# A change to a kernel

A Trainium2 kernel in raw Bass. Each change is traced through the code before it is run; then its result is given, and at the end why.

## The inputs

From the reference program:

~~~python
kernel_name = 'mk_dlrm_tower_d1_rec_r8_170c80'
~~~

The reference program's inputs, by name, type and shape:

~~~text
r_dense_t: float32 [512, 256]
ids: int32 [512, 26]
tbl_0: float32 [1250, 64]
tbl_1: float32 [12500, 64]
tbl_2: float32 [125000, 64]
tbl_3: float32 [12500, 64]
tbl_4: float32 [1250, 64]
tbl_5: float32 [1000, 64]
tbl_6: float32 [12500, 64]
tbl_7: float32 [1250, 64]
tbl_8: float32 [12500, 64]
tbl_9: float32 [125000, 64]
tbl_10: float32 [1000, 64]
tbl_11: float32 [1000, 64]
tbl_12: float32 [1250, 64]
tbl_13: float32 [12500, 64]
tbl_14: float32 [12500, 64]
tbl_15: float32 [12500, 64]
tbl_16: float32 [12500, 64]
tbl_17: float32 [1000, 64]
tbl_18: float32 [1000, 64]
tbl_19: float32 [1250, 64]
tbl_20: float32 [1000, 64]
tbl_21: float32 [125000, 64]
tbl_22: float32 [1000, 64]
tbl_23: float32 [1250, 64]
tbl_24: float32 [1000, 64]
tbl_25: float32 [1000, 64]
W_top1: float32 [768, 512]
b_top1: float32 [512]
W_top2: float32 [512, 256]
b_top2: float32 [256]
W_top3: float32 [256, 1]
L0_rec_Wd: float32 [128, 256]
L0_rec_gd: float32 [128]
L0_rec_bd: float32 [128]
L0_rec_Ws: float32 [128, 64]
L0_rec_gs: float32 [128]
L0_rec_bs: float32 [128]
L0_rec_Wsi: float32 [32, 26]
L0_rec_gsi: float32 [32]
L0_rec_bsi: float32 [32]
L0_rec_Wl: float32 [512, 528]
L0_rec_gl: float32 [512]
L0_rec_bl: float32 [512]
~~~

## The kernel

This version passes the check below. Parts that the changes do not touch are left out, as marked.

~~~python
from contextlib import ExitStack
import concourse.bass as bass
from concourse import mybir
F32 = mybir.dt.float32
I32 = mybir.dt.int32
ALU = mybir.AluOpType
ACT = mybir.ActivationFunctionType
AX = mybir.AxisListType.X
P = 128
BATCH, NSP, DSP = 512, 26, 64
E, PROJ = 128, 32
FLIN, FOUT = 512, 384
DENSE, H1, H2 = 256, 512, 256
EPS = 1e-5
BLOCKS, BU, HS, US = 4, 4, 64, 16
UNITS = BLOCKS * BU
BS = 2 * HS
SLOTS = HS * NSP // P
ALL_SLOTS = BLOCKS * SLOTS
NEW = ((0, 4), (4, 7), (7, 10), (10, 13))
SPAN = 6
KD, KZ, K1, K2 = DENSE // P, FOUT // P, H1 // P, H2 // P
COLS = PROJ + 1
CW = 5
FIRST = [max(1, CW * q) for q in range(7)]
ROWS = [PROJ + 1 - i for i in FIRST]
BASE = [0] + [PROJ + 2 + sum(ROWS[1:q]) for q in range(1, 7)]
KL = BASE[6] + ROWS[6]
EXTRA = PROJ
LAST = BLOCKS - 1
LINEAR = BU + 2
PS = BS // 2
EARLY, ALL = (9, 9, 10), FLIN // P * CW
FIRST_IDS = 2 * NEW[0][1]
NA = PROJ + 2
GQ = 8
WIDTHS = (KD * E, E, P, SLOTS * PROJ, SLOTS * SPAN, 1, PROJ, CW * PROJ, CW, 1, CW, 1, CW, 1,
          K1 + 2 * K2 + 2 * KZ)
SMALL = [sum(WIDTHS[:n]) for n in range(len(WIDTHS) + 1)]
def first_sample(c):
    return P * c // NSP
def pieces(j):
    out = []
    for c in range(SLOTS):
        lo = max(US * j, first_sample(c))
        hi = min(US * j + US - 1, (P * c + P - 1) // NSP)
        if lo <= hi:
            out.append((c, lo, hi + 1))
    return out
def tower(nc, table, ids, small, rows, bs_rows, dense, wl, w1, w2, out):
    with ExitStack() as ctx:
        def sb(name, shape, dt=F32):
            return ctx.enter_context(nc.sbuf_tensor(name, shape, dt))
        def ps(name):
            return ctx.enter_context(nc.psum_tensor(name, [P, 512], F32))
        def sem(name):
            return ctx.enter_context(nc.semaphore(name))
        ids_sb = sb("ids_sb", [P, 4 * ALL_SLOTS], I32)
        first_ids = ids_sb[:, 0:2 * FIRST_IDS].rearrange("p (a n) -> p a n", a=2)
        more_ids = ids_sb[:, 2 * FIRST_IDS:].rearrange("p (a n) -> p a n", a=2)
        row_id = sb("row_id", [P, 2 * ALL_SLOTS], I32)
        small_sb = sb("small_sb", [P, SMALL[-1]])
        (wd_f, ws_sb, eye_sb, wsi_f, mask_f, sel_sb, one_i, one_j, at_x, g_i, g_j, b_i, b_j, one_row, cols_sb) = (
            small_sb[:, lo:hi] for lo, hi in zip(SMALL[:-1], SMALL[1:]))
        wd_sb = wd_f.rearrange("p (k e) -> p k e", k=KD)
        b1_c = cols_sb[:, 0:K1]
        b2_c = cols_sb[:, K1:K1 + K2]
        w3_c = cols_sb[:, K1 + K2:K1 + 2 * K2]
        gl_c = cols_sb[:, K1 + 2 * K2:K1 + 2 * K2 + KZ]
        bl_c = cols_sb[:, K1 + 2 * K2 + KZ:K1 + 2 * K2 + 2 * KZ]
        rows_sb = sb("rows_sb", [P, 3 * E])
        gs_b, gd_b, bd_b = (rows_sb[:, n * E:(n + 1) * E] for n in range(3))
        bs_sb = sb("bs_sb", [1, E + H2])
        part = sb("part", [1, BS])
        eps_c = sb("eps_c", [P, 1])
        first_root = sb("first_root", [P, 1])
        ones2 = sb("ones2", [P, 2])
        ones_sb = sb("ones_sb", [P, P])
        ws_mean = sb("ws_mean", [P, 1])
        ws_c = sb("ws_c", [P, E])
        ws_g = sb("ws_g", [P, E])
        wsT = sb("wsT", [E, P])
        gram = sb("gram", [P, P])
        wsi_sum = sb("wsi_sum", [P, SLOTS])
        wsi_c = sb("wsi_c", [P, SLOTS, PROJ])
        wsi_x = sb("wsi_x", [P, SLOTS, SPAN, PROJ])
        wsum = sb("wsum", [1, PROJ])
        bias = sb("bias", [P, PROJ])
        B = sb("B", [P, 2, US * PROJ])
        dense_sb = sb("dense_sb", [P, KD, BATCH])
        wl_sb = sb("wl_sb", [P, CW, FLIN])
        wl_g = sb("wl_g", [P, CW, FLIN])
        gg = sb("gg", [P, CW])
        wl_sum = sb("wl_sum", [P, CW])
        wl_off = sb("wl_off", [P, CW])
        mstat = sb("mstat", [P, 6])
        mmv = sb("mmv", [P, 2])
        m_off = sb("m_off", [P, 1])
        dj = sb("dj", [P, CW, PROJ])
        am = sb("am", [P, CW, NA])
        w1_sb = sb("w1_sb", [P, KZ + KD, H1])
        w1_g = sb("w1_g", [P, KZ, H1])
        b1_z = sb("b1_z", [P, K1])
        w2_sb = sb("w2_sb", [P, K1, H2])
        xstat = sb("xstat", [P, 4, 6])
        xmv = sb("xmv", [P, 4, 2])
        xsd = sb("xsd", [P, 4])
        xr = sb("xr", [P, 4])
        xn = sb("xn", [P, 4, E])
        xT = sb("xT", [P, BATCH])
        g_sb = sb("g_sb", [P, ALL_SLOTS, P])
        sT = sb("sT", [P, 2, 4 * P])
        prod = sb("prod", [P, 4 * P])
        qA = sb("qA", [P, 8])
        sdA = sb("sdA", [P, 8])
        rA = sb("rA", [P, 8])
        U = sb("U", [P, 2, US * PROJ])
        sqB = sb("sqB", [P, 2, US * PROJ])
        ssB = sb("ssB", [P, 2, US])
        sdB = sb("sdB", [P, 2, US])
        rB = sb("rB", [P, 2, US])
        T = sb("T", [P, 2, 2, US, 2 + PROJ])
        Zs = sb("Zs", [PROJ, 2, 2, 7 * CW, PS])
        Zt = sb("Zt", [P, BLOCKS, 2, CW, PS])
        zT = sb("zT", [P, KZ * BS])
        z_sq = sb("z_sq", [P, FLIN // P * BS])
        zsd = sb("zsd", [P, BS])
        zr = sb("zr", [P, BS])
        hd = sb("hd", [P, K1, BATCH])
        h1 = sb("h1", [P, K1 * BS])
        h1T = sb("h1T", [P, K1 * BS])
        h2T = sb("h2T", [P, K2 * BS])
        h1T_last = sb("h1T_last", [P, K1 * BS])
        h2T_last = sb("h2T_last", [P, K2 * BS])
        y_sb = sb("y_sb", [1, BATCH])
        psT, psG, psU, psZ, psW, psH = ps("psT"), ps("psG"), ps("psU"), ps("psZ"), ps("psW"), ps("psH")
        psB = [ps("psB0"), ps("psB1")]
        psX = psB[0]
        psD = [psW, psH, psW, psH]
        psL, psV, psF, psO, psY = [psZ, psZ, psT, psU], psG, [psH, psB[0], psB[1]], [psU, psT], psG
        psS = [psH, psH, psG]
        psW_third = [psW, psH]
        d_ids, d_more, d_small, d_rows, d_bs, d_dense, d_wl, d_w1d, d_w1, d_w2, d_out = (
            sem(n) for n in ("d_ids", "d_more", "d_small", "d_rows", "d_bs", "d_dense", "d_wl", "d_w1d", "d_w1",
                             "d_w2", "d_out"))
        gathered = [sem(f"gathered{n}") for n in range(ALL_SLOTS)]
        ids_added, more_added = sem("ids_added"), sem("more_added")
        eps_ready, fills = sem("eps_ready"), sem("fills")
        w_prep = sem("w_prep")
        wsT_done, wsT_ready, gram_done, gram_ready = (sem(n) for n in ("wsT_done", "wsT_ready", "gram_done",
                                                                      "gram_ready"))
        wsi_ready, wsum_done, wsum_ready = sem("wsi_ready"), sem("wsum_done"), sem("wsum_ready")
        bias_done, bias_kept, B_added = sem("bias_done"), sem("bias_kept"), sem("B_added")
        x_mul, x_stat, x_sd, x_tr, x_col, xT_ready, x1_done, x1_ready = (
            sem(n) for n in ("x_mul", "x_stat", "x_sd", "x_tr", "x_col", "xT_ready", "x1_done", "x1_ready"))
        am_ready, wl_scaled, m_done, m_kept = sem("am_ready"), sem("wl_scaled"), sem("m_done"), sem("m_kept")
        bz_done, bz_ready, w1_ready = sem("bz_done"), sem("bz_ready"), sem("w1_ready")
        wl_summed, m_prep, m_shift = sem("wl_summed"), sem("m_prep"), sem("m_shift")
        hd_biased = sem("hd_biased")
        hd_done, hd_ready = sem("hd_done"), sem("hd_ready")
        tr_done, sT_ready, G_done, A_mul, A_sum, A_q, A_sd, A_r, s_scaled = (
            sem(n) for n in ("tr_done", "sT_ready", "G_done", "A_mul", "A_sum", "A_q", "A_sd", "A_r", "s_scaled"))
        U_done, U_ready = sem("U_done"), sem("U_ready")
        B_done, B_squared, B_summed, B_sd, B_recip, T_ready = (
            sem(n) for n in ("B_done", "B_squared", "B_summed", "B_sd", "B_recip", "T_ready"))
        x_in, Z_done, Z_kept = sem("x_in"), sem("Z_done"), sem("Z_kept")
        d_zt = [sem(f"d_zt{b}") for b in range(BLOCKS)]
        d_zt_act, d_zt_pool = sem("d_zt_act"), sem("d_zt_pool")
        W_done, zT_ready, W_squared, W_summed, W_sd, W_recip = (
            sem(n) for n in ("W_done", "zT_ready", "W_squared", "W_summed", "W_sd", "W_recip"))
        h1_done, h1_scaled, h1_added, h1_ready, h2_done, h2_ready, y_done, y_copied = (
            sem(n) for n in ("h1_done", "h1_scaled", "h1_added", "h1_ready", "h2_done", "h2_ready", "y_done",
                             "y_copied"))
        W_f, zT_f, sq_f, hd_scaled, h1_f, h1a_f, h1T_f, h2_f = (
            sem(n) for n in ("W_f", "zT_f", "sq_f", "hd_scaled", "h1_f", "h1a_f", "h1T_f", "h2_f"))
        h2T_f = [sem(f"h2T_f{f}") for f in range(K2)]
        def z_places(u, gq):
            b, lo = u // BU, 2 * US * (u % 2) + GQ * gq
            bank = psZ if u < UNITS - 1 else psU
            return (Zs[:, b % 2, u % BU // 2, 0:COLS, lo:lo + GQ],
                    bank[gq * PROJ:(gq + 1) * PROJ, 0:GQ * COLS].rearrange("p (c s) -> p c s", s=GQ))
        def relay(queue, b, q, lo, hi, landed):
            queue.dma_start(Zt[BASE[q]:BASE[q] + ROWS[q], b, lo:hi, :, :],
                            Zs[FIRST[q] - 1:PROJ, b % 2, lo:hi, CW * q:CW * (q + 1), :]).then_inc(landed, 16)
        block = ctx.enter_context(nc.Block())
        @block.sync
        def _(sp):
            sp.dma_start(ids_sb[:, 0:2 * FIRST_IDS], ids[:, 0:2 * FIRST_IDS]).then_inc(d_ids, 16)
            sp.dma_start(small_sb[:, :], small).then_inc(d_small, 16)
            sp.dma_start(ids_sb[:, 2 * FIRST_IDS:], ids[:, 2 * FIRST_IDS:]).then_inc(d_more, 16)
            sp.dma_start(w1_sb[:, KZ:, :], w1[:, KZ:, :]).then_inc(d_w1d, 16)
            sp.wait_ge(gathered[3], 32)
            sp.dma_start(wl_sb[:, :, :], wl).then_inc(d_wl, 16)
            sp.wait_ge(gathered[7], 32)
            sp.dma_start(w1_sb[:, 0:KZ, :], w1[:, 0:KZ, :]).then_inc(d_w1, 16)
            sp.wait_ge(gathered[11], 32)
            sp.dma_start(w2_sb[:, :, :], w2).then_inc(d_w2, 16)
            for b in range(BLOCKS - 1):
                sp.wait_ge(Z_kept, 4 * BU * (b + 1))
                if b == 0:
                    sp.wait_ge(fills, 5)
                for q in range(7):
                    relay(sp, b, q, 0, 2, d_zt[b])
            sp.wait_ge(Z_kept, 4 * (UNITS - 2))
            for q in range(7):
                relay(sp, LAST, q, 0, 1, d_zt[LAST])
            sp.wait_ge(Z_kept, 4 * UNITS)
            for q in (0, 3, 5):
                relay(sp, LAST, q, 1, 2, d_zt[LAST])
            sp.wait_ge(y_copied, BLOCKS)
            sp.dma_start(out.rearrange("b o -> o b"), y_sb[:, :]).then_inc(d_out, 16)
            sp.wait_ge(d_out, 16)
        @block.gpsimd
        def _(pool):
            pool.wait_ge(d_ids, 16)
            pool.tensor_tensor(row_id[:, 0:FIRST_IDS], first_ids[:, 0, :], first_ids[:, 1, :],
                               ALU.add).then_inc(ids_added, 1)
            pool.wait_ge(ids_added, 1)
            for k in range(ALL_SLOTS):
                if 2 * k == FIRST_IDS:
                    pool.wait_ge(more_added, 1)
                for h in range(2):
                    pool.indirect_dma_start(
                        g_sb[:, k, h * DSP:(h + 1) * DSP], None, table,
                        bass.IndirectOffsetOnAxis(row_id[:, 2 * k + h:2 * k + h + 1], 0),
                    ).then_inc(gathered[k], 16)
            pool.wait_ge(Z_kept, 4 * UNITS)
            for q in (2, 6):
                relay(pool, LAST, q, 1, 2, d_zt_pool)
        @block.tensor
        def _(pe):
            def transposes(u):
                b, (lo, hi) = u // BU, NEW[u % BU]
                if u:
                    pe.wait_ge(sT_ready, u)
                for n, c in enumerate(range(lo, hi)):
                    pe.wait_ge(gathered[SLOTS * b + c], 32)
                    mm = pe.transpose(psT[:, n * P:(n + 1) * P], g_sb[:, SLOTS * b + c, :], eye_sb)
                mm.then_inc(tr_done, 1)
            def norms(u):
                lo, hi = NEW[u % BU]
                pe.wait_ge(sT_ready, u + 1)
                if u == 0:
                    pe.wait_ge(gram_ready, 2)
                else:
                    pe.wait_ge(A_mul, u)
                for n in range(hi - lo):
                    mm = pe.matmul(psG[:, n * P:(n + 1) * P], sT[:, u % 2, n * P:(n + 1) * P], gram[:, :],
                                   start=True, stop=True)
                mm.then_inc(G_done, 1)
            def mix(u):
                b, j = u // BU, u % BU
                pe.wait_ge(s_scaled, u + 1)
                if u == 0:
                    pe.wait_ge(wsi_ready, 1)
                    pe.wait_ge(bias_kept, 1)
                else:
                    pe.wait_ge(U_ready, u)
                ps_ = pieces(j)
                for n, (c, lo, hi) in enumerate(ps_):
                    s0 = first_sample(c)
                    mm = pe.matmul(psU[:, (lo - US * j) * PROJ:(hi - US * j) * PROJ], g_sb[:, SLOTS * b + c, :],
                                   wsi_x[:, c, lo - s0:hi - s0, :], start=(n == 0), stop=(n == len(ps_) - 1),
                                   skip_group_check=True)
                mm.then_inc(U_done, 1)
            def project(u):
                last = u == UNITS - 1
                if last:
                    pe.wait_ge(B_added, 2 * u - 1)
                    pe.matmul(psB[0][:, :].rearrange("p (s j) -> p s j", j=PROJ), bs_sb[0:1, 0:E],
                              wsum[:, :].rearrange("p (o j) -> p o j", o=1).broadcast_to([1, US, PROJ]),
                              start=True, stop=False)
                pe.wait_ge(U_ready, u + 1)
                if u == 0:
                    pe.wait_ge(xT_ready, 1)
                else:
                    pe.wait_ge(B_added, 2 * u)
                for h in range(2):
                    pe.matmul(psB[h][:, :], ws_g[h * DSP:(h + 1) * DSP, :], U[h * DSP:(h + 1) * DSP, u % 2, :],
                              start=not (last and h == 0), stop=True).then_inc(B_done, 1)
            def inner(u):
                pe.wait_ge(x_in, u + 1)
                if u == UNITS - 1:
                    pe.wait_ge(U_ready, UNITS)
                elif u:
                    pe.wait_ge(Z_kept, 4 * u)
                bank = psZ if u < UNITS - 1 else psU
                for quarters in ((0, 1, 2, 3),) if u < UNITS - 1 else ((0, 1), (2, 3)):
                    pe.wait_ge(T_ready, 2 * u + 1 + quarters[-1] // 2)
                    for n in range(GQ):
                        for gq in quarters:
                            h, s = gq // 2, (gq % 2) * GQ + n
                            mm = pe.matmul(bank[gq * PROJ:(gq + 1) * PROJ, n:GQ * COLS:GQ],
                                           T[:, u % 2, h, s, 2:2 + PROJ], T[:, u % 2, h, s, 0:COLS],
                                           start=True, stop=True)
                            if n == GQ - 1:
                                mm.then_inc(Z_done, 1)
            def linear(b, lo, hi):
                if lo == 0:
                    pe.wait_ge(d_zt[b], 7 * 16)
                    if b:
                        pe.wait_ge(h2_ready, b)
                    else:
                        pe.wait_ge(x1_ready, 1)
                        pe.wait_ge(m_kept, 1)
                elif b == LAST - 1:
                    pe.wait_ge(y_copied, b)
                for n in range(lo, hi):
                    f, jj = n // CW, n % CW
                    bank, at = (psW, f) if b < LAST - 1 else (psW_third[f // 2], f % 2)
                    mm = pe.matmul(bank[:, at * BS:(at + 1) * BS], wl_g[0:KL, jj, f * P:(f + 1) * P],
                                   Zt[0:KL, b, :, jj, :], start=(jj == 0), stop=(jj == CW - 1))
                if hi == ALL or b == LAST - 1:
                    mm.then_inc(W_done, 1)
            def variance(b):
                pe.wait_ge(W_squared, b + 1 if b < LAST - 1 else BLOCKS)
                if b == 0:
                    pe.wait_ge(bz_ready, 1)
                elif b < LAST - 1:
                    pe.wait_ge(y_copied, b)
                else:
                    pe.wait_ge(A_mul, UNITS)
                for f in range(FLIN // P):
                    mm = pe.matmul(psS[b][:, 0:BS], ones_sb[:, :], z_sq[:, f * BS:(f + 1) * BS], start=(f == 0),
                                   stop=(f == FLIN // P - 1))
                mm.then_inc(W_summed, 1)
            def top1(b, f, to):
                for k in range(KZ):
                    mm = pe.matmul(to, w1_g[:, k, f * P:(f + 1) * P], zT[:, k * BS:(k + 1) * BS], start=(k == 0),
                                   stop=(k == KZ - 1))
                return mm
            def layer1(b):
                pe.wait_ge(zT_ready, b + 1)
                pe.wait_ge(W_sd, b + 1)
                if b == 0:
                    pe.wait_ge(w1_ready, KZ)
                for f in range(K1):
                    mm = top1(b, f, psH[:, f * BS:(f + 1) * BS])
                mm.then_inc(h1_done, 1)
            def third_layer1():
                pe.wait_ge(zT_ready, BLOCKS)
                pe.wait_ge(T_ready, 2 * UNITS)
                for f in range(K1):
                    mm = top1(LAST - 1, f, psB[f // 2][:, f % 2 * BS:(f % 2 + 1) * BS])
                    if f % 2:
                        mm.then_inc(h1_done, 1)
            def third_layer2(k_lo, k_hi):
                for k in range(k_lo, k_hi):
                    pe.wait_ge(h1_ready, LAST + k // 2)
                    for f in range(K2):
                        mm = pe.matmul(psW[:, f * BS:(f + 1) * BS], w2_sb[:, k, f * P:(f + 1) * P],
                                       h1T[:, k * BS:(k + 1) * BS], start=(k == 0 and f == 0),
                                       stop=(k == K1 - 1), skip_group_check=True)
                if k_hi == K1:
                    mm.then_inc(h2_done, 1)
            def layer2(b):
                pe.wait_ge(h1_ready, b + 1)
                if b == 0:
                    pe.wait_ge(d_w2, 16)
                for f in range(K2):
                    for k in range(K1):
                        mm = pe.matmul(psW[:, f * BS:(f + 1) * BS], w2_sb[:, k, f * P:(f + 1) * P],
                                       h1T[:, k * BS:(k + 1) * BS], start=(k == 0), stop=(k == K1 - 1))
                mm.then_inc(h2_done, 1)
            def output(b):
                pe.wait_ge(h2_ready, b + 1)
                pe.wait_ge(h1_scaled, b + 1)
                for k in range(K2):
                    mm = pe.matmul(psH[0:1, FOUT:FOUT + BS], w3_c[:, k:k + 1], h2T[:, k * BS:(k + 1) * BS],
                                   start=(k == 0), stop=(k == K2 - 1))
                mm.then_inc(y_done, 1)
            def last_linear(f):
                at = f % 2 * BS if f < 2 else 0
                for jj in range(CW):
                    mm = pe.matmul(psL[f][:, at:at + BS], wl_g[0:KL, jj, f * P:(f + 1) * P],
                                   Zt[0:KL, LAST, :, jj, :], start=(jj == 0), stop=(jj == CW - 1))
                mm.then_inc(W_f, 1)
            def last_block():
# ... lines 379 to 412 left out
                for k in range(K2):
                    mm = pe.matmul(psZ[0:1, 0:BS], w3_c[:, k:k + 1], h2T[:, k * BS:(k + 1) * BS],
                                   start=(k == 0), stop=(k == K2 - 1))
                mm.then_inc(y_done, 1)
# ... lines 417 to 421 left out
            def dense_part(f):
                if f == 0:
                    pe.wait_ge(d_w1d, 16)
                if f >= 2:
                    pe.wait_ge(hd_ready, f - 1)
                for k in range(KD):
                    mm = pe.matmul(psD[f][:, :], w1_sb[:, KZ + k, f * P:(f + 1) * P], dense_sb[:, k, :],
                                   start=(k == 0), stop=(k == KD - 1))
                mm.then_inc(hd_done, 1)
            def bias_part():
                pe.wait_ge(d_w1, 16)
                pe.wait_ge(x1_ready, 1)
                for f in range(K1):
                    for k in range(KZ):
                        mm = pe.matmul(psH[:, f:f + 1], w1_sb[:, k, f * P:(f + 1) * P], bl_c[:, k:k + 1],
                                       start=(k == 0), stop=(k == KZ - 1))
                mm.then_inc(bz_done, 1)
            def shift_part(lo, hi):
                if lo == 0:
                    pe.wait_ge(am_ready, 1)
                    pe.wait_ge(hd_ready, 3)
                    pe.wait_ge(d_wl, 16)
                for jj in range(lo, hi):
                    mm = pe.matmul(psW[0:NA, :], am[0:KL, jj, :], wl_sb[0:KL, jj, :], start=(jj == 0),
                                   stop=(jj == CW - 1))
                if hi == CW:
                    mm.then_inc(m_done, 1)
            def x_part():
                pe.wait_ge(x_col, 1)
                for s in range(4):
                    mm = pe.transpose(psB[0][:, s * P:(s + 1) * P], xn[:, s, :], eye_sb)
                mm.then_inc(x_tr, 1)
            def x_sum():
                pe.wait_ge(xT_ready, 1)
                pe.wait_ge(hd_ready, 4)
                pe.matmul(psH[EXTRA:EXTRA + 2, :], ones2[:, :], xT[:, :], start=True, stop=True).then_inc(x1_done, 1)
# ... lines 458 to 466 left out
            pe.wait_ge(wsT_ready, 1)
            pe.matmul(psG[:, 0:P], wsT[:, :], wsT[:, :], start=True, stop=True).then_inc(gram_done, 1)
            pe.wait_ge(w_prep, 5)
            pe.matmul(psU[0:1, 0:PROJ], sel_sb, wsi_c[:, 0, :], start=True, stop=True).then_inc(wsum_done, 1)
# ... lines 471 to 479 left out
            def step(t):
# ... lines 481 to 486 left out
                if t + 1 < UNITS:
                    norms(t + 1)
                if late and j == 1 and t < UNITS - 1:
                    linear(b, EARLY[b], ALL)
                if t:
# ... lines 492 to 501 left out
                if t == 3:
                    bias_part()
                if late and j == 0:
                    if b:
                        output(b - 1)
                    linear(b, 0, EARLY[b])
                if late and j == 1 and t < UNITS - 1:
                    variance(b)
                if late and j == 2:
                    layer1(b)
                if late and j == 3:
                    layer2(b)
            for t in range(UNITS):
# ... lines 515 to 521 left out
        def _(act):
            def rows_out(u):
                lo, hi = NEW[u % BU]
                act.wait_ge(tr_done, u + 1)
                if u >= 2:
                    act.wait_ge(G_done, u - 1)
                act.activation(sT[:, u % 2, 0:(hi - lo) * P], psT[:, 0:(hi - lo) * P], ACT.Copy).then_inc(sT_ready, 1)
            def deviation_a(u):
                n = 2 * (NEW[u % BU][1] - NEW[u % BU][0])
                act.wait_ge(A_q, u + 1)
                if u:
                    act.wait_ge(A_r, u)
                act.activation(sdA[:, 0:n], qA[:, 0:n], ACT.Sqrt, bias=eps_c[:, :], scale=1.0 / E).then_inc(A_sd, 1)
            def keep_u(u):
                act.wait_ge(U_done, u + 1)
                if u >= 2:
                    act.wait_ge(B_done, 2 * (u - 1))
                act.activation(U[:, u % 2, :], psU[:, :], ACT.Copy).then_inc(U_ready, 1)
            def squares_b(u, h):
                if u == UNITS - 1 and h == 0:
                    act.wait_ge(B_done, 2 * u + 1)
                    at = psB[0][:, :]
                else:
                    act.wait_ge(B_added, min(2 * u + h + 1, 2 * UNITS - 1))
                    at = B[:, h, :]
                if u:
                    act.wait_ge(B_summed, 2 * (u - 1) + h + 1)
                act.activation(sqB[:, h, :], at, ACT.Square).then_inc(B_squared, 1)
            def deviation_b(u, h):
                act.wait_ge(B_summed, 2 * u + h + 1)
                if u:
                    act.wait_ge(B_recip, 2 * (u - 1) + h + 1)
                act.activation(sdB[:, h, :], ssB[:, h, :], ACT.Sqrt, bias=eps_c[:, :],
                               scale=1.0 / PROJ).then_inc(B_sd, 1)
            def enter_x(u):
                if u == 0:
                    act.wait_ge(xT_ready, 1)
                    act.wait_ge(fills, 2)
                if u >= 2:
                    act.wait_ge(Z_done, 4 * (u - 1))
                act.activation(T[:, u % 2, :, :, 1:2],
                               xT[:, 2 * US * u:2 * US * (u + 1)].rearrange("p (h s o) -> p h s o", h=2, o=1),
                               ACT.Copy).then_inc(x_in, 1)
            def keep_z(u, gq):
                b, j = u // BU, u % BU
                act.wait_ge(Z_done, 4 * u + gq + 1)
                if j == 0 and gq == 0:
                    if b == 0:
                        act.wait_ge(fills, 5)
                    if b >= 2:
                        act.wait_ge(d_zt[b - 2], 7 * 16)
                to, product = z_places(u, gq)
                act.activation(to, product, ACT.Copy).then_inc(Z_kept, 1)
            def squares_w(b):
                act.wait_ge(W_done, b + 1)
                if b:
                    act.wait_ge(W_summed, b)
                act.activation(z_sq[:, :], psW[:, :], ACT.Square).then_inc(W_squared, 1)
            def third_squares(g):
                if g == 0:
                    act.wait_ge(zT_ready, LAST)
                    act.wait_ge(W_summed, LAST - 1)
                act.wait_ge(W_done, LAST + g)
                act.activation(z_sq[:, 2 * g * BS:2 * (g + 1) * BS], psW_third[g][:, 0:2 * BS],
                               ACT.Square).then_inc(W_squared, 1)
            def deviation_w(b):
                act.wait_ge(W_summed, b + 1)
                if b:
                    act.wait_ge(W_recip, b)
                bank = psS[b] if b < LAST else psV
                act.activation(zsd[:, :], bank[:, 0:BS], ACT.Sqrt, bias=eps_c[:, :], scale=1.0 / FLIN).then_inc(W_sd, 1)
            def relu1(b):
                act.wait_ge(h1_added, b + 1)
                if b:
                    act.wait_ge(h2_done, b)
                act.activation(h1T[:, :], h1[:, :], ACT.Relu).then_inc(h1_ready, 1)
            def relu2(b):
                act.wait_ge(h2_done, b + 1)
                if b:
                    act.wait_ge(y_done, b)
                for f in range(K2):
                    last = act.activation(h2T[:, f * BS:(f + 1) * BS], psW[:, f * BS:(f + 1) * BS], ACT.Relu,
                                          bias=b2_c[:, f:f + 1])
                last.then_inc(h2_ready, 1)
            act.wait_ge(d_ids, 16)
            act.dma_start(dense_sb[:, :, :], dense).then_inc(d_dense, 16)
            act.dma_start(rows_sb[:, :], rows.broadcast_to([P, rows.shape[1]])).then_inc(d_rows, 16)
            act.dma_start(bs_sb[:, :], bs_rows).then_inc(d_bs, 16)
            act.wait_ge(eps_ready, 1)
# ... lines 611 to 617 left out
            def keep_hd(f):
                act.wait_ge(hd_done, f + 1)
                act.activation(hd[:, f, :], psD[f][:, :], ACT.Copy).then_inc(hd_ready, 1)
# ... lines 621 to 644 left out
            act.wait_ge(x_tr, 1)
            act.activation(xT[:, :], psB[0][:, :], ACT.Copy).then_inc(xT_ready, 1)
            deviation_a(0)
            keep_hd(2)
            def step(t):
                b, j = (t - LINEAR) // BU, (t - LINEAR) % BU
                late = 0 <= b < LAST
                if late and j == 0 and b:
                    relu2(b - 1)
                if late and j == 2:
                    deviation_w(b)
                keep_u(t)
                if t + 1 < UNITS:
                    rows_out(t + 1)
                else:
                    third_squares(0)
                prepare(t)
                if late and j == 3:
                    relu1(b)
                squares_b(t, 0)
                squares_b(t, 1)
                enter_x(t)
                if t + 1 < UNITS:
                    deviation_a(t + 1)
                if late and j == 1 and t < UNITS - 1:
                    squares_w(b)
                if 0 < t < UNITS - 1:
# ... lines 672 to 677 left out
                    keep_z(t - 1, 1)
                    keep_z(t - 1, 2)
                elif t:
                    keep_z(t - 1, 1)
                    keep_z(t - 1, 2)
                    deviation_b(t, 1)
                    keep_z(t - 1, 3)
                else:
                    deviation_b(t, 1)
                if t == 0:
                    keep_hd(3)
                if t == 1:
                    act.wait_ge(x1_done, 1)
                    act.wait_ge(fills, 5)
                    act.activation(Zt[EXTRA:EXTRA + 2, :, :, 0, :],
                                   psH[EXTRA:EXTRA + 2, :].rearrange("p (b h s) -> p b h s", b=BLOCKS, h=2),
                                   ACT.Identity, bias=one_row[EXTRA:EXTRA + 2, :]).then_inc(x1_ready, 1)
            for t in range(UNITS):
                step(t)
            keep_z(UNITS - 1, 0)
            keep_z(UNITS - 1, 1)
            act.wait_ge(Z_kept, 4 * UNITS)
            for q in (1, 4):
                relay(act, LAST, q, 1, 2, d_zt_act)
            deviation_w(LAST - 1)
            for g in range(2):
                act.wait_ge(h1_added, LAST + g)
                act.wait_ge(h2_done, LAST - 1)
                act.activation(h1T[:, 2 * g * BS:2 * (g + 1) * BS], h1[:, 2 * g * BS:2 * (g + 1) * BS],
                               ACT.Relu).then_inc(h1_ready, 1)
            act.wait_ge(W_summed, LAST)
            act.wait_ge(zT_f, 2)
            act.activation(z_sq[:, 0:2 * BS], psZ[:, 0:2 * BS], ACT.Square).then_inc(sq_f, 2)
            act.wait_ge(zT_f, 3)
            act.activation(z_sq[:, 2 * BS:3 * BS], psT[:, 0:BS], ACT.Square).then_inc(sq_f, 1)
            relu2(LAST - 1)
            act.wait_ge(W_f, 4)
            act.activation(z_sq[:, 3 * BS:4 * BS], psU[:, 0:BS], ACT.Square).then_inc(sq_f, 1)
            deviation_w(LAST)
            for n, (lo, hi) in enumerate(((0, 2), (2, 3), (3, 4))):
                act.wait_ge(h1a_f, n + 1)
                act.activation(h1T_last[:, lo * BS:hi * BS], h1[:, lo * BS:hi * BS], ACT.Relu).then_inc(h1T_f, 1)
            act.wait_ge(h2_f, 1)
            act.activation(h2T_last[:, 0:BS], psO[0][:, 0:BS], ACT.Relu).then_inc(h2T_f[0], 1)
        @block.vector
        def _(dve):
            def mult_a(u):
                b, (lo, hi) = u // BU, NEW[u % BU]
                n = hi - lo
                dve.wait_ge(G_done, u + 1)
                dve.tensor_tensor(prod[:, 0:n * P], psG[:, 0:n * P],
                                  g_sb[:, SLOTS * b + lo:SLOTS * b + hi, :].rearrange("p k d -> p (k d)"),
                                  ALU.mult).then_inc(A_mul, 1)
            def sums_a(u):
                n = NEW[u % BU][1] - NEW[u % BU][0]
                dve.wait_ge(A_mul, u + 1)
                dve.tensor_reduce(qA[:, 0:2 * n], prod[:, 0:n * P].rearrange("p (m d) -> p m d", d=DSP), AX,
                                  ALU.add).then_inc(A_sum, 1)
                dve.wait_ge(A_sum, u + 1)
                dve.tensor_scalar(qA[:, 0:2 * n], qA[:, 0:2 * n], 0.0, None, ALU.max).then_inc(A_q, 1)
            def recip_a(u):
                n = NEW[u % BU][1] - NEW[u % BU][0]
                dve.wait_ge(A_sd, u + 1)
                dve.reciprocal(rA[:, 0:2 * n], sdA[:, 0:2 * n]).then_inc(A_r, 1)
            def scale_a(u):
                b, (lo, hi) = u // BU, NEW[u % BU]
                n = hi - lo
                dve.wait_ge(A_r, u + 1)
                s = g_sb[:, SLOTS * b + lo:SLOTS * b + hi, :].rearrange("p k (h d) -> p (k h) d", h=2)
                dve.tensor_tensor(s, s, rA[:, 0:2 * n].rearrange("p (m o) -> p m o", o=1).broadcast_to([P, 2 * n, DSP]),
                                  ALU.mult).then_inc(s_scaled, 1)
            def add_b(u, h):
                dve.wait_ge(B_done, 2 * u + h + 1)
                if u:
                    dve.wait_ge(T_ready, 2 * (u - 1) + h + 1)
                dve.tensor_tensor(B[:, h, :].rearrange("p (s j) -> p s j", j=PROJ),
                                  psB[h][:, :].rearrange("p (s j) -> p s j", j=PROJ),
                                  bias[:, :].rearrange("p (o j) -> p o j", o=1).broadcast_to([P, US, PROJ]),
                                  ALU.add).then_inc(B_added, 1)
            def sums_b(u, h):
                dve.wait_ge(B_squared, 2 * u + h + 1)
                dve.tensor_reduce(ssB[:, h, :], sqB[:, h, :].rearrange("p (s j) -> p s j", j=PROJ), AX,
                                  ALU.add).then_inc(B_summed, 1)
            def recip_b(u, h):
                dve.wait_ge(B_sd, 2 * u + h + 1)
                dve.reciprocal(rB[:, h, :], sdB[:, h, :]).then_inc(B_recip, 1)
            def norm_b(u, h):
                dve.wait_ge(B_recip, 2 * u + h + 1)
                if u >= 2:
                    dve.wait_ge(Z_done, 4 * (u - 1))
                at = psB[0][:, :] if u == UNITS - 1 and h == 0 else B[:, h, :]
                dve.tensor_tensor(T[:, u % 2, h, :, 2:], at.rearrange("p (s j) -> p s j", j=PROJ),
                                  rB[:, h, :].rearrange("p (s o) -> p s o", o=1).broadcast_to([P, US, PROJ]),
                                  ALU.mult).then_inc(T_ready, 1)
            def keep_zT(b):
                dve.wait_ge(W_squared, b + 1)
                if b:
                    dve.wait_ge(h1_done, b)
                dve.tensor_copy(zT[:, :], psW[:, 0:FOUT]).then_inc(zT_ready, 1)
            def recip_w(b):
                dve.wait_ge(W_sd, b + 1)
                if b:
                    dve.wait_ge(h1_scaled, b)
                dve.reciprocal(zr[:, :], zsd[:, :]).then_inc(W_recip, 1)
            def scale_h1(b):
                dve.wait_ge(W_recip, b + 1)
                dve.wait_ge(h1_done, b + 1)
                if b:
                    dve.wait_ge(h1_ready, b)
                dve.tensor_tensor(h1[:, :].rearrange("p (f s) -> p f s", f=K1),
                                  psH[:, :].rearrange("p (f s) -> p f s", f=K1),
                                  zr[:, :].rearrange("p (o s) -> p o s", o=1).broadcast_to([P, K1, BS]),
                                  ALU.mult).then_inc(h1_scaled, 1)
            def add_hd(b):
                dve.wait_ge(h1_scaled, b + 1)
                if b == 0:
                    dve.wait_ge(hd_biased, K1)
                h = h1[:, :].rearrange("p (f s) -> p f s", f=K1)
                dve.tensor_tensor(h, h, hd[:, :, b * BS:(b + 1) * BS], ALU.add).then_inc(h1_added, 1)
            def third_zT(g):
                if g == 0:
                    dve.wait_ge(W_done, LAST)
                    dve.wait_ge(h1_done, LAST - 1)
                    dve.tensor_copy(zT[:, 0:2 * BS], psW_third[0][:, 0:2 * BS]).then_inc(zT_ready, 1)
                else:
                    dve.wait_ge(W_squared, BLOCKS)
                    dve.tensor_copy(zT[:, 2 * BS:3 * BS], psW_third[1][:, 0:BS]).then_inc(zT_ready, 1)
            def third_scale_h1():
                dve.wait_ge(W_recip, LAST)
                dve.wait_ge(h1_ready, LAST - 1)
                for g in range(2):
                    h = h1[:, 2 * g * BS:2 * (g + 1) * BS].rearrange("p (f s) -> p f s", f=2)
                    dve.wait_ge(h1_done, LAST + g)
                    dve.tensor_tensor(h, psB[g][:, 0:2 * BS].rearrange("p (f s) -> p f s", f=2),
                                      zr[:, :].rearrange("p (o s) -> p o s", o=1).broadcast_to([P, 2, BS]),
                                      ALU.mult).then_inc(h1_scaled, 1)
                    dve.wait_ge(h1_scaled, LAST + g)
                    dve.tensor_tensor(h, h, hd[:, 2 * g:2 * (g + 1), (LAST - 1) * BS:LAST * BS],
                                      ALU.add).then_inc(h1_added, 1)
            def last_block():
                dve.wait_ge(W_f, 2)
                dve.tensor_copy(zT[:, 0:2 * BS], psZ[:, 0:2 * BS]).then_inc(zT_f, 2)
                dve.wait_ge(W_f, 3)
                dve.tensor_copy(zT[:, 2 * BS:3 * BS], psT[:, 0:BS]).then_inc(zT_f, 1)
                dve.wait_ge(W_sd, BLOCKS)
                for g in range(2):
                    h = hd[:, 2 * g:2 * (g + 1), LAST * BS:]
                    dve.tensor_tensor(h, h, zsd[:, :].rearrange("p (o s) -> p o s", o=1).broadcast_to([P, 2, BS]),
                                      ALU.mult).then_inc(hd_scaled, 1)
                dve.wait_ge(h1_ready, BLOCKS)
                for n, (lo, hi) in enumerate(((0, 2), (2, 3), (3, 4))):
                    dve.wait_ge(hd_scaled, 1 if n == 0 else 2)
                    dve.wait_ge(h1_f, n + 1)
                    dve.tensor_tensor(h1[:, lo * BS:hi * BS].rearrange("p (f s) -> p f s", f=hi - lo),
                                      psF[n][:, 0:(hi - lo) * BS].rearrange("p (f s) -> p f s", f=hi - lo),
                                      hd[:, lo:hi, LAST * BS:], ALU.add).then_inc(h1a_f, 1)
                dve.reciprocal(part[:, :], zsd[0:1, :]).then_inc(W_recip, 1)
                dve.wait_ge(h2_f, 2)
                dve.tensor_scalar(h2T_last[:, BS:2 * BS], psO[1][:, 0:BS], 0.0, None, ALU.max).then_inc(h2T_f[1], 1)
                dve.wait_ge(y_done, LAST)
                dve.tensor_copy(y_sb[:, (LAST - 1) * BS:LAST * BS], psZ[0:1, 0:BS]).then_inc(y_copied, 1)
                dve.wait_ge(W_recip, BLOCKS)
                dve.wait_ge(y_done, BLOCKS)
                dve.tensor_tensor(y_sb[:, LAST * BS:], psY[0:1, 0:BS], part[:, :], ALU.mult).then_inc(y_copied, 1)
            def copy_y(b):
                dve.wait_ge(y_done, b + 1)
                dve.tensor_copy(y_sb[:, b * BS:(b + 1) * BS],
                                psH[0:1, FOUT:FOUT + BS]).then_inc(y_copied, 1)
            dve.memset(eps_c[:, :], EPS).then_inc(eps_ready, 1)
            dve.memset(ones2[:, 0:1], 1.0).then_inc(fills, 1)
            dve.memset(T[:, :, :, :, 0:1], 1.0).then_inc(fills, 1)
            dve.memset(Zs[:, :, :, COLS:, :], 0.0).then_inc(fills, 1)
            dve.memset(ones2[:, 1:2], 0.0)
            dve.memset(gram[:, :], 0.0)
            dve.memset(ones_sb[:, :], 1.0).then_inc(fills, 1)
            dve.memset(Zt[EXTRA:EXTRA + 32, :, :, :, :], 0.0).then_inc(fills, 1)
            dve.wait_ge(d_more, 16)
            dve.tensor_tensor(row_id[:, FIRST_IDS:], more_ids[:, 0, :], more_ids[:, 1, :],
# ... lines 856 to 858 left out
            dve.wait_ge(w_prep, 1)
            dve.scalar_tensor_tensor(out=ws_c[:, :], in0=ws_mean[:, :].broadcast_to([P, E]), scalar=-1.0 / E,
                                     in1=ws_sb, op0=ALU.mult, op1=ALU.add).then_inc(w_prep, 1)
            wsi = wsi_f.rearrange("p (c j) -> p c j", c=SLOTS)
# ... lines 863 to 866 left out
            dve.scalar_tensor_tensor(
                out=wsi_c[:, :, :], scalar=-1.0 / PROJ, in1=wsi, op0=ALU.mult, op1=ALU.add,
                in0=wsi_sum[:, :].rearrange("p (c o) -> p c o", o=1).broadcast_to([P, SLOTS, PROJ]),
            ).then_inc(w_prep, 1)
            mask = mask_f.rearrange("p (c w) -> p c w", c=SLOTS)
            def spread(c):
                return dve.tensor_tensor(
                    wsi_x[:, c, :, :], wsi_c[:, c:c + 1, :].broadcast_to([P, SPAN, PROJ]),
                    mask[:, c, :].rearrange("p (w o) -> p w o", o=1).broadcast_to([P, SPAN, PROJ]), ALU.mult)
            dve.wait_ge(w_prep, 5)
            for c in range(9):
# ... lines 878 to 883 left out
            for h in range(2):
                hs = slice(h * DSP, (h + 1) * DSP)
                dve.tensor_copy(gram[hs, hs], psG[hs, hs]).then_inc(gram_ready, 1)
            dve.wait_ge(x_stat, 1)
            for s in range(4):
# ... lines 889 to 893 left out
            dve.wait_ge(x_sd, 1)
            dve.reciprocal(xr[:, :], xsd[:, :]).then_inc(x_stat, 1)
            dve.wait_ge(x_stat, 3)
            for s in range(4):
# ... lines 898 to 901 left out
            dve.tensor_tensor(xn[:, :, :], xn[:, :, :],
                              gd_b.rearrange("p (o e) -> p o e", o=1).broadcast_to([P, 4, E]), ALU.mult).then_inc(x_stat, 1)
            dve.wait_ge(x_stat, 5)
            dve.tensor_tensor(xn[:, :, :], xn[:, :, :],
                              bd_b.rearrange("p (o e) -> p o e", o=1).broadcast_to([P, 4, E]), ALU.add).then_inc(x_col, 1)
            dve.wait_ge(bias_done, 1)
            dve.tensor_copy(bias[:, :], psU[:, 0:PROJ]).then_inc(bias_kept, 1)
# ... lines 909 to 922 left out
            def step(t):
                b, j = (t - LINEAR) // BU, (t - LINEAR) % BU
                late = 0 <= b < LAST
                if late and j == 2:
                    recip_w(b)
                if late and j == 3:
                    scale_h1(b)
                    add_hd(b)
# ... lines 931 to 946 left out
                if t + 1 < UNITS:
                    mult_a(t + 1)
                    sums_a(t + 1)
                if late and j == 0 and b:
                    copy_y(b - 1)
                sums_b(t, 0)
# ... lines 953 to 959 left out
                norm_b(t, 1)
                if late and j == 1 and t < UNITS - 1:
                    keep_zT(b)
                if t == 3:
# ... lines 964 to 981 left out
def kernel(**inputs):
# ... lines 983 to 987 left out
    def chunks(a):
        a = a.reshape(BLOCKS, BU, 2, US, NSP).transpose(0, 2, 1, 3, 4).reshape(BLOCKS, 2, SLOTS, P)
        return np.ascontiguousarray(a.transpose(3, 0, 2, 1).reshape(P, 2 * ALL_SLOTS))
    def on_partitions(a):
        return np.ascontiguousarray(a.reshape(-1, P, a.shape[1]).transpose(1, 0, 2))
    def full(a):
        return np.concatenate([a, np.zeros((P - a.shape[0], a.shape[1]), a.dtype)])
# ... lines 995 to 1004 left out
    for q in range(7):
        for n in range(ROWS[q]):
            row_of[BASE[q] + n] = FIRST[q] + n
            col_of[BASE[q] + n] = np.arange(CW * q, CW * (q + 1))
    i = np.broadcast_to(row_of[:, None], (P, CW))
    j = col_of - 1
    pair = (j >= 1) & (j < i)
    x_pair = (col_of == 1) & (i >= 1)
    none = PROJ * (PROJ + 1) // 2
    at = np.where(pair | x_pair, i * (i - 1) // 2 + j, none)
    wl = x["L0_rec_Wl"].T
    wl = np.concatenate([wl, np.zeros((1, FLIN), wl.dtype)])[at]
    gsi = np.concatenate([np.ones(1, np.float32), x["L0_rec_gsi"]])
    bsi = np.concatenate([np.zeros(1, np.float32), x["L0_rec_bsi"]])
# ... lines 1019 to 1028 left out
    arrays = {
        "table": np.concatenate(tables, axis=0),
        "ids": np.concatenate([a[:, lo:hi] for lo, hi in ((0, FIRST_IDS), (FIRST_IDS, 2 * ALL_SLOTS))
                               for a in (chunks(x["ids"]), chunks(np.broadcast_to(starts, (BATCH, NSP))))], axis=1),
        "small": np.concatenate([
            on_partitions(x["L0_rec_Wd"].T).reshape(P, KD * E), ws2, np.eye(P, dtype=np.float32), wsi, mask, sel,
# ... lines 1035 to 1043 left out
    args = [nc.dram_tensor(f"in_{n}", a.shape, mybir.dt.from_np(a.dtype), kind="ExternalInput").ap()
            for n, a in arrays.items()]
    out = nc.dram_tensor("out_y", (BATCH, 1), F32, kind="ExternalOutput").ap()
# ... lines 1047 to 1050 left out
~~~

## The check

Each version is built for the chip and then run in the instruction-level simulator with its race detector on. The run must end, and the outputs must be finite and agree with the reference within bounds. A version can fail by a data race, a semaphore race, a deadlock, NaN or inf, wrong values, a read of memory that it has not written, or a refusal by the build. The simulator fills memory that was never written with NaN and refuses most reads of bytes that still belong to an earlier tile.

## Change 1, to the kernel above

~~~diff
--- before.py
+++ after.py
@@ -113,12 +113,11 @@
         prod = sb("prod", [P, 4 * P])
         qA = sb("qA", [P, 8])
         sdA = sb("sdA", [P, 8])
-        rA = sb("rA", [P, 8])
         U = sb("U", [P, 2, US * PROJ])
         sqB = sb("sqB", [P, 2, US * PROJ])
         ssB = sb("ssB", [P, 2, US])
         sdB = sb("sdB", [P, 2, US])
-        rB = sb("rB", [P, 2, US])
+        rB_last = sb("rB_last", [P, US])
         T = sb("T", [P, 2, 2, US, 2 + PROJ])
         Zs = sb("Zs", [PROJ, 2, 2, 7 * CW, PS])
         Zt = sb("Zt", [P, BLOCKS, 2, CW, PS])
@@ -136,6 +135,8 @@
         psT, psG, psU, psZ, psW, psH = ps("psT"), ps("psG"), ps("psU"), ps("psZ"), ps("psW"), ps("psH")
         psB = [ps("psB0"), ps("psB1")]
         psX = psB[0]
+        rB = psZ[:, 3 * P:3 * P + 2 * US].rearrange("p (h s) -> p h s", h=2)
+        rA = psZ[:, 3 * P + 2 * US:3 * P + 2 * US + 8]
         psD = [psW, psH, psW, psH]
         psL, psV, psF, psO, psY = [psZ, psZ, psT, psU], psG, [psH, psB[0], psB[1]], [psU, psT], psG
         psS = [psH, psH, psG]
@@ -760,14 +761,15 @@
                                   ALU.add).then_inc(B_summed, 1)
             def recip_b(u, h):
                 dve.wait_ge(B_sd, 2 * u + h + 1)
-                dve.reciprocal(rB[:, h, :], sdB[:, h, :]).then_inc(B_recip, 1)
+                r = rB_last[:, :] if u == UNITS - 1 and h == 0 else rB[:, h, :]
+                dve.reciprocal(r, sdB[:, h, :]).then_inc(B_recip, 1)
             def norm_b(u, h):
                 dve.wait_ge(B_recip, 2 * u + h + 1)
                 if u >= 2:
                     dve.wait_ge(Z_done, 4 * (u - 1))
-                at = psB[0][:, :] if u == UNITS - 1 and h == 0 else B[:, h, :]
+                at, r = (psB[0][:, :], rB_last[:, :]) if u == UNITS - 1 and h == 0 else (B[:, h, :], rB[:, h, :])
                 dve.tensor_tensor(T[:, u % 2, h, :, 2:], at.rearrange("p (s j) -> p s j", j=PROJ),
-                                  rB[:, h, :].rearrange("p (s o) -> p s o", o=1).broadcast_to([P, US, PROJ]),
+                                  r.rearrange("p (s o) -> p s o", o=1).broadcast_to([P, US, PROJ]),
                                   ALU.mult).then_inc(T_ready, 1)
             def keep_zT(b):
                 dve.wait_ge(W_squared, b + 1)
~~~

### Trace

1. The diff, hunk by hunk:
 - Hunk 1 removes the SBUF tensors `rA` [P, 8] and `rB` [P, 2, US], and adds `rB_last` [P, US].
 - Hunk 2 makes `rB` a view of `psZ` columns 384 to 415, and `rA` a view of `psZ` columns 416 to 423.
 - Hunk 3, `recip_b`, writes `rB_last` for u=15, h=0 and `rB[:, h, :]` otherwise.
 - Hunk 4, `norm_b`, reads the same choice. No semaphore is changed.

2. Space and column overlap. SBUF shrinks slightly. A `psZ` bank holds 512 fp32 columns, and 416+8=424 fits. `inner` writes `n:GQ*COLS:GQ`, columns 0 to 263. `last_linear` writes `psZ` at 0 to 255, and the third block's output uses `psZ[0:1, 0:BS]`, columns 0 to 127. No printed access overlaps the bytes at 384 to 423. `2*n` for `rA` is at most 8, since `NEW[0]` gives n=4.

3. Could the accumulate bits spoil `rA` or `rB`? `inner` uses `start=True`, which clears bits over the bank but not data, so values written by Vector stay. No matmul lands on those columns. This closes.

4. Operand legality. Vector writes fp32 to PSUM, a 4-byte type, at aligned columns. At most one tensor input may come from PSUM. `scale_a` takes `g_sb` (SBUF) and `rA` (PSUM). `norm_b` for ordinary u takes `B` (SBUF) and `rB` (PSUM). For u=15, h=0 it takes `psB[0]` (PSUM) and `rB_last` (SBUF). For u=15, h=1 it takes `B[:, 1, :]` and `rB`. All are legal.

5. First writers. `recip_a(u)` writes `rA` before `scale_a(u)`, which waits `A_r >= u+1`. `recip_b(u, h)` writes before `norm_b(u, h)`, which waits `B_recip >= 2u+h+1`. `rB_last` is written by `recip_b(15, 0)` and read by `norm_b(15, 0)` after `B_recip >= 31`. No stale or unwritten read.

6. The bank itself. The Trainium skill's PSUM page says two different engines touching one bank in one 32-partition quadrant at the same time is a collision, even at disjoint columns and even for two reads. `rA` and `rB` span all 128 partitions, hence all four quadrants of the bank that TensorE writes in `inner` and ScalarE reads in `keep_z`. Do the old semaphores keep those apart from the new Vector accesses?

7. Last trip, t=15. `z_places(14, gq)` picks `psZ`, since 14 < 15. On this trip Scalar issues `deviation_b(t, 1)`, then `keep_z(t - 1, 1)` and `keep_z(t - 1, 2)`. `deviation_b(15, 1)` raises `B_sd` to 32. Vector's `recip_b(15, 1)` waits only for `B_sd >= 32`, then writes `rB[:, 1, :]`, `psZ` columns 400 to 415 on partitions 0 to 127. Scalar meanwhile runs `keep_z(14, 2)`, which waits `Z_done >= 59` and reads `psZ` partitions 64 to 95, columns 0 to 263. Neither waits for the other: no `Z_kept` wait is in `recip_b`. `norm_b(15, 1)` waits `Z_done >= 56` and `B_recip >= 32`, which also says nothing of `keep_z(14, 2)`. `recip_b(15, 1)` and `keep_z(14, 2)`: same bank, same quadrant, unordered.

8. Middle trip, u=5. `inner(5)` waits `x_in >= 6`, `Z_kept >= 20` and `T_ready >= 12`, then writes `psZ`. `T_ready` 12 comes from `norm_b(5, 1)`. Vector goes on to `recip_a` of a later unit, which waits only `A_sd >= u+1`. That increment comes from `deviation_a`, waiting on `A_q` and `A_r`. The printed `deviation_a(t + 1)` stands before the printed `keep_z(t - 1, 1)` on Scalar, so it does not stand behind `inner(t-1)`'s later evacuations. `scale_a` reads `rA` with only `A_r`. These accesses may meet `inner` matmuls too. The exact places of `recip_a` and `scale_a` in `step` are left out.

9. First trip, u=0. `inner(0)` starts after `T_ready >= 2`, so `recip_b(0, *)` and `norm_b(0, *)` are ordered before it. The first trip is clean for `rB`; the overlap starts once `inner` and its evacuations run beside the next unit's reciprocals.

10. Is the surrounding code built to avoid this? `keep_zT(b)` waits `W_squared >= b+1` before reading `psW` that Scalar also reads, and `third_zT(1)` waits `W_squared >= BLOCKS`; two mere readers are serialised. The new `psZ` accesses have no such wait.

11. Weighing. Values, operands, space and semaphore counts hold, and no wait was added that could block. What remains is Vector access to `psZ` unordered with Scalar reads and TensorE writes in all quadrants, recurring through the units. The forecast is a data race of the PSUM bank-conflict kind, found before any output comparison.

Verdict before the run: it fails with a data race (chance of passing: 5 in 100).

### Result

The version failed with a data race.

~~~text
PsumBankConflict: PSUM bank conflict (core 0): DVE WRITE(psZ) and the earlier PE WRITE(psZ) both use PSUM bank 3, partitions 0-31, and nothing orders them: the earlier instruction is PE instruction #85 and engine DVE is only synchronized with PE instructions through #56.
Prior Instruction I-549 :  PE Matmult out=[dt.float32@psZ_set+7:[[512, 32], [8, 33]]] in=[dt.float32@T_set+238:[[2176, 128], [1, 33]], dt.float32@T_set+240:[[2176, 128], [1, 32]]] start_tensor_calc=True stop_tensor_calc=True tile_size=(128, 32) tile_position=(0, 0)  update:S[Z_done]++1
Current Instruction I-2365 : DVE Reciprocal wait:S[A_sd]>=3 out=[dt.float32@psZ_set+416:[[512, 128], [1, 6]]] in=[dt.float32@sdA_set:[[8, 128], [1, 6]]]  update:S[A_r]++1
~~~

## Trying a fix

Step 8 found it: `recip_a(2)`, waiting `A_sd` 3, writes `rA` at `psZ` column 416 beside `inner`'s PE #85, synchronized only through #56. Step 7 covers `rB`. Both need banks idle during use: `rA` in `psG`, `rB` in `psB[h]`, whose next writers can wait for `s_scaled` and `T_ready`.

~~~diff
--- before.py
+++ after.py
@@ -136,6 +136,6 @@
         psB = [ps("psB0"), ps("psB1")]
         psX = psB[0]
-        rB = psZ[:, 3 * P:3 * P + 2 * US].rearrange("p (h s) -> p h s", h=2)
-        rA = psZ[:, 3 * P + 2 * US:3 * P + 2 * US + 8]
+        rB = [bank[:, 0:US] for bank in psB]
+        rA = psG[:, 0:8]
         psD = [psW, psH, psW, psH]
         psL, psV, psF, psO, psY = [psZ, psZ, psT, psU], psG, [psH, psB[0], psB[1]], [psU, psT], psG
@@ -245,5 +245,5 @@
                     pe.wait_ge(gram_ready, 2)
                 else:
-                    pe.wait_ge(A_mul, u)
+                    pe.wait_ge(s_scaled, u)
                 for n in range(hi - lo):
                     mm = pe.matmul(psG[:, n * P:(n + 1) * P], sT[:, u % 2, n * P:(n + 1) * P], gram[:, :],
@@ -268,5 +268,5 @@
                 last = u == UNITS - 1
                 if last:
-                    pe.wait_ge(B_added, 2 * u - 1)
+                    pe.wait_ge(T_ready, 2 * u - 1)
                     pe.matmul(psB[0][:, :].rearrange("p (s j) -> p s j", j=PROJ), bs_sb[0:1, 0:E],
                               wsum[:, :].rearrange("p (o j) -> p o j", o=1).broadcast_to([1, US, PROJ]),
@@ -276,5 +276,5 @@
                     pe.wait_ge(xT_ready, 1)
                 else:
-                    pe.wait_ge(B_added, 2 * u)
+                    pe.wait_ge(T_ready, 2 * u)
                 for h in range(2):
                     pe.matmul(psB[h][:, :], ws_g[h * DSP:(h + 1) * DSP, :], U[h * DSP:(h + 1) * DSP, u % 2, :],
@@ -321,5 +321,5 @@
                     pe.wait_ge(y_copied, b)
                 else:
-                    pe.wait_ge(A_mul, UNITS)
+                    pe.wait_ge(s_scaled, UNITS)
                 for f in range(FLIN // P):
                     mm = pe.matmul(psS[b][:, 0:BS], ones_sb[:, :], z_sq[:, f * BS:(f + 1) * BS], start=(f == 0),
@@ -762,5 +762,5 @@
             def recip_b(u, h):
                 dve.wait_ge(B_sd, 2 * u + h + 1)
-                r = rB_last[:, :] if u == UNITS - 1 and h == 0 else rB[:, h, :]
+                r = rB_last[:, :] if u == UNITS - 1 and h == 0 else rB[h]
                 dve.reciprocal(r, sdB[:, h, :]).then_inc(B_recip, 1)
             def norm_b(u, h):
@@ -768,5 +768,5 @@
                 if u >= 2:
                     dve.wait_ge(Z_done, 4 * (u - 1))
-                at, r = (psB[0][:, :], rB_last[:, :]) if u == UNITS - 1 and h == 0 else (B[:, h, :], rB[:, h, :])
+                at, r = (psB[0][:, :], rB_last[:, :]) if u == UNITS - 1 and h == 0 else (B[:, h, :], rB[h])
                 dve.tensor_tensor(T[:, u % 2, h, :, 2:], at.rearrange("p (s j) -> p s j", j=PROJ),
                                   r.rearrange("p (s o) -> p s o", o=1).broadcast_to([P, US, PROJ]),
~~~

Each reciprocal is written after its bank's product has been read, and the next matmul there waits for its last reader. The new waits should not block: `rows_out(u)` follows `keep_u(u - 1)`, hence `s_scaled` u, and `keep_u(u)` follows `deviation_b(u - 1, 1)`. `third_layer1` already waits `T_ready` 32. The remaining risk is a left-out use of `psG` or `psB`, or a left-out order that closes a cycle; it looks small. Chance of passing: 88 in 100.

The patched version passed the check.

The run confirms that the patched version passes the whole check; it was not run on a chip. The patch cures the fault: the next matmuls in `psG` and `psB` wait for the last reader of `rA` or `rB`. It gives up the overlap of `project(u)` with `norm_b(u - 1, 1)`, the first matmul of the last unit apart. For the middle trips, "`keep_u(u)` follows `deviation_b(u - 1, 1)`" guesses at left-out lines. No hunk was tested alone.

## Why change 1 failed

The rule comes from the message, and the Trainium skill's PSUM page agrees: two engines in one bank and quadrant must be ordered, even at disjoint columns. Before the change `rA` and `rB` were in SBUF, so the reciprocals shared no PSUM bank with `inner` or `keep_z`.

A chip would be exposed too: if the accesses overlap, the PSUM page gives `PSUM_COLLISION`, and a Vector write can be mostly dropped. Not run on a chip.

The trace in hindsight. The forecast was right. Step 6 found the rule and step 8 the reported kind of pair: `recip_a`, held only by `A_sd`, against `inner` matmuls. The message settles step 8's "may meet" with `recip_a(2)` and `inner(0)`.

Step 7's pair, `recip_b(15, 1)` against `keep_z(14, 2)`, recounts correctly (`B_sd` 32, `Z_done` 59, columns 400 to 415), but no run shows it. The patched version lacks it, since `rB[1]` is in `psB[1]`.

Step 1 numbers four hunks; the diff has three, and the third holds both `recip_b` and `norm_b`. What it says of their lines holds.

Step 3's "No matmul lands on those columns" also rests on the left-out part of `last_block`, and step 8 on the left-out place of `recip_a`.

To carry over. When a scratch tensor moves from SBUF into unused columns of a PSUM bank, list every other engine's access to that bank and quadrant, and find a semaphore chain ordering each against the scratch reads and writes; disjoint columns do not help.
